# A change to a kernel

A Trainium2 kernel in Tile. Each change is traced through the code before it is run; then its result is given, and at the end why.

## The inputs

From the reference program:

~~~python
kernel_name = 'mk_adj_preln_d4_adj_128_7f21da'
~~~

The reference program's inputs, by name, type and shape:

~~~text
x: float32 [2708, 128]
adj: float32 [2708, 2708]
L0_gnn_weight: float32 [128, 128]
L0_gnn_att_src: float32 [1, 128]
L0_gnn_att_dst: float32 [1, 128]
L1_gnn_weight: float32 [128, 128]
L2_gnn_W_n: float32 [128, 128]
L2_gnn_b_n: float32 [128]
L2_gnn_W_c: float32 [128, 128]
L2_gnn_b_c: float32 [128]
L2_gnn_gamma: float32 [128]
L2_gnn_beta: float32 [128]
L3_gnn_W: float32 [128, 128]
L3_gnn_a: float32 [1, 256]
~~~

## The kernel

This version passes the check below. Parts that the changes do not touch are left out, as marked.

~~~python
from contextlib import ExitStack, contextmanager
import concourse.bass as bass
import concourse.tile as tile
from concourse import mybir
from concourse.masks import make_identity
from concourse._compat import with_exitstack
F32 = mybir.dt.float32
BF16 = mybir.dt.bfloat16
I32 = mybir.dt.int32
U8 = mybir.dt.uint8
F8 = mybir.dt.float8e4
F32R = mybir.dt.float32r
# ... lines 13 to 16 left out
def binary(
# ... lines 18 to 21 left out
    adj: bass.AP,
    adj_t: bass.AP,
    w0: bass.AP,
    att_src: bass.AP,
    att_dst: bass.AP,
    w1: bass.AP,
    w_n: bass.AP,
    b_n: bass.AP,
    w_c: bass.AP,
    b_c: bass.AP,
    gamma: bass.AP,
    beta: bass.AP,
    w3: bass.AP,
    a3: bass.AP,
    out: bass.AP,
):
    nc = tc.nc
    P = 128
    N, D = x.shape
    assert D == P
    T = -(-N // P)
    TF = N // P
    NPAD = T * P
    TAIL = N - TF * P
# ... lines 46 to 49 left out
    E0 = [(c, min(c + 512, N)) for c in range(0, N, 512)]
    TILES = [range(c // P, min(c // P + 4, T)) for c, _ in E0]
    NB = len(E0)
    CUT = 3 * 512
# ... lines 54 to 56 left out
    def cols(t):
        return slice(t * P, (t + 1) * P)
    def vcols(t):
        return slice(t * P, t * P + rows(t))
    def tiles_of(b):
        return slice(TILES[b][0], TILES[b][-1] + 1)
    def spans(b):
        lo = E0[b][0]
        return slice(lo, lo + len(TILES[b]) * P)
    nc.scalar.preload_act_table_set("natural_log_exp_and_others")
    dram = ctx.enter_context(tc.tile_pool(name="dram", bufs=1, space=bass.MemoryType.DRAM))
    const = ctx.enter_context(tc.tile_pool(name="const", bufs=1))
    big = ctx.enter_context(tc.tile_pool(name="big", bufs=1))
    small = ctx.enter_context(tc.tile_pool(name="small", bufs=2))
    ps_acc = ctx.enter_context(tc.tile_pool(name="ps_acc", bufs=1, space=bass.MemoryType.PSUM))
    ps = ctx.enter_context(tc.tile_pool(name="ps", bufs=2, space=bass.MemoryType.PSUM))
    def bank():
        return ps.tile([P, 512], F32, tag="bank", name="bank")
    def acc_bank(b):
        return ps_acc.tile([P, 512], F32, tag=f"acc{b}", name=f"acc{b}")
    adj8_d = dram.tile([NPAD, N], F8, name="adj8_d")
    adjt8_d = dram.tile([N, N], U8, name="adjt8_d")
    xs = big.tile([P, T, D], F32, name="xs")
    nc.vector.memset(xs[:, TF:, :], 0.0)
    for t0 in range(0, TF, 4):
        t1 = min(t0 + 4, TF)
        nc.sync.dma_start(
            xs[:, t0:t1, :], x[t0 * P : t1 * P, :].rearrange("(t p) d -> p t d", p=P)
        )
    nc.sync.dma_start(xs[:TAIL, TF, :], x[TF * P :, :])
    ident = const.tile([P, P], F32, name="ident")
    make_identity(nc, ident)
    ones = const.tile([P, P], F32, name="ones")
    nc.gpsimd.memset(ones, 1.0)
    neg_half = const.tile([P, T], F32, name="neg_half")
    nc.gpsimd.memset(neg_half, -0.5)
    def load(name, shape, src, queue):
        t = const.tile(shape, F32, name=name)
        queue.dma_start(t, src)
        return t
    def vectors(name, vs, queue):
        row = const.tile([len(vs), P], F32, name=name + "_r")
        for i, v in enumerate(vs):
            queue.dma_start(row[i : i + 1, :], v.rearrange("(o p) -> o p", o=1))
        p = bank()
        nc.tensor.transpose(p[:, : len(vs)], row, ident[: len(vs), : len(vs)])
        t = const.tile([P, len(vs)], F32, name=name)
# ... lines 104 to 110 stand in the diff
        t = const.tile([P, P], F32, name=name)
        nc.vector.tensor_copy(t, p[:, :P])
        return t
    def with_scores(name, w_rhs, w_lhs, pair):
        e = const.tile([P, P + 2], F32, name=name)
        nc.vector.tensor_copy(e[:, :P], w_rhs)
        p = bank()
# ... lines 118 to 126 stand in the diff
        s = small.tile([P, T], F32, tag="isq", name="isq")
        nc.vector.tensor_scalar_add(s[:, :n], src, add)
        nc.gpsimd.tensor_tensor(dst, s[:, :n], neg_half[:, :n], ALU.pow)
    st = big.tile([P, T, 6], F32, name="st")
    mv = big.tile([P, T, 2], F32, name="mv")
    rstd = big.tile([P, T], F32, name="rstd")
    shift = big.tile([P, T], F32, name="shift")
    def layernorm(b, dst, factor=None):
        ts = tiles_of(b)
        for t in TILES[b]:
            nc.vector.bn_stats(st[:, t, :], xs[:, t, :])
            nc.vector.bn_aggr(mv[:, t, :], st[:, t, :])
        inv_sqrt(rstd[:, ts], mv[:, ts, 1], 1e-5)
        if factor is not None:
            nc.vector.tensor_mul(rstd[:, ts], rstd[:, ts], factor[:, ts])
        nc.vector.scalar_tensor_tensor(shift[:, ts], mv[:, ts, 0], -1.0, rstd[:, ts], ALU.mult, ALU.mult)
        for q, t in enumerate(TILES[b]):
            nc.scalar.activation(
                dst[:, q, :], xs[:, t, :], AF.Relu, bias=shift[:, t : t + 1], scale=rstd[:, t : t + 1]
            )
    def turned(p, src, b):
        for q in range(len(TILES[b])):
            nc.tensor.transpose(p[:, cols(q)], src[:, q, :], ident)
    def turned_flat(p, src, b):
        for q in range(len(TILES[b])):
            nc.tensor.transpose(p[:, cols(q)], src[:, cols(q)], ident)
    def evacuate(b, dst, acc):
        w = E0[b][1] - E0[b][0]
# ... lines 155 to 160 left out
    deg = const.tile([P, T], F32, name="deg")
    nc.gpsimd.memset(deg, 0.0)
    odd = const.tile([P, T], F32, name="odd")
    nc.gpsimd.memset(odd, 0.0)
    dis = const.tile([P, T], F32, name="dis")
# ... lines 166 to 168 left out
    adjt8 = graph.tile([P, T, N], F8, name="adjt8")
    nc.gpsimd.memset(adjt8[:, TF, :].bitcast(I32), 0)
    streaming = ExitStack()
    stream = streaming.enter_context(tc.tile_pool(name="stream", bufs=4))
    def fill(src, t):
        a = stream.tile([P, N], F32, tag="a", name="a")
        if rows(t) < P:
            nc.gpsimd.memset(a, 0.0)
        nc.sync.dma_start(a[: rows(t), :], src[t * P : t * P + rows(t), :])
# ... lines 178 to 188 stand in the diff
        latest = traced[-1]
        yield
        start = next(k for k in reversed(range(len(traced))) if traced[k] is latest) + 1
        before_it = {}
        for k, ins in enumerate(traced):
            if k >= start and ins.engine in before_it:
                tc.add_manual_dep(
                    ins,
                    before_it[ins.engine].name,
                    mybir.DependencyInfo(mybir.DependencyClass.NoSync, mybir.DependencyReason.DATA),
                    reason="in_order",
                )
            before_it[ins.engine] = ins
    edge_pool = tc.tile_pool(name="edge", bufs=2, side="right")
    edge = edge_pool.__enter__()
    hw_last = edge.tile([P, 2, P], F32, tag="hw_last", name="hw_last", bufs=1)
    with ExitStack() as s0:
        l0 = s0.enter_context(tc.tile_pool(name="l0", bufs=1))
        hw = l0.tile([P, T, P], F32, name="hw")
        acc_d = l0.tile([P, N], F32, name="acc_d")
        esw = l0.tile([P, T, 2, 2], F32, name="esw")
        nc.vector.memset(esw, 0.0)
        es = l0.tile([P, T], F32, name="es")
        sg = l0.tile([P, T], F32, name="sg")
        one_hot = l0.tile([P, 2, 2], F32, name="one_hot")
# ... lines 214 to 253 stand in the diff
                o = lo if values.shape[-1] == N else lo - h * CUT
                nc.tensor.matmul(
                    den[32 * g : 32 * g + 2, : hi - lo],
                    weights[:, h, :],
                    values[:, o : o + hi - lo],
                    start=g not in begun,
                    stop=last,
                )
                begun.add(g)
        def numerators(stationary, tau, b, first, last):
            lo, hi = E0[b]
            o = lo - (b // 3) * CUT
# ... lines 266 to 314 stand in the diff
    ys = mid.enter_context(tc.tile_pool(name="ys", bufs=1, reuse_waits="tile"))
    y_hi = ys.tile([P, T, P], F32R, tag="y_hi", name="y_hi")
    y_lo = ys.tile([P, T, P], F32R, tag="y_lo", name="y_lo")
    cast = mid.enter_context(tc.tile_pool(name="cast", bufs=3, reuse_waits="tile"))
    def normed():
        return cast.tile([P, 4, P], F32, tag="y", name="y", bufs=2)
    def halves(hi, lo, src, b):
        ts = tiles_of(b)
        n = len(TILES[b])
        nc.vector.tensor_copy(hi[:, ts, :], src[:, :n, :])
        nc.vector.tensor_sub(lo[:, ts, :], src[:, :n, :], hi[:, ts, :].bitcast(F32))
    def ln_stats(b):
        ts = tiles_of(b)
        for t in TILES[b]:
            nc.vector.bn_stats(st[:, t, :], xs[:, t, :])
        for t in TILES[b]:
            nc.vector.bn_aggr(mv[:, t, :], st[:, t, :])
        inv_sqrt(rstd[:, ts], mv[:, ts, 1], 1e-5)
    def ln_scale(b, factor=None):
        ts = tiles_of(b)
        if factor is not None:
            nc.vector.tensor_mul(rstd[:, ts], rstd[:, ts], factor[:, ts])
        nc.vector.scalar_tensor_tensor(shift[:, ts], mv[:, ts, 0], -1.0, rstd[:, ts], ALU.mult, ALU.mult)
    def ln_apply(b, dst):
        for q, t in enumerate(TILES[b]):
            nc.scalar.activation(
                dst[:, q, :], xs[:, t, :], AF.Relu, bias=shift[:, t : t + 1], scale=rstd[:, t : t + 1]
# ... lines 342 to 349 left out
    def to_row(b, acc, eng):
        lo, hi = E0[b]
        (nc.scalar.copy if eng is nc.scalar else nc.vector.tensor_copy)(row_b[:, lo:hi], acc[:, : hi - lo])
    PASSES = ([0, 1, 2, 3], [4, 5])
    first_p, second_p = PASSES
    PHASES = [first_p, second_p, first_p, second_p]
    SLOTS = 4 * T
    width = [sum(E0[b][1] - E0[b][0] for b in p) / 512 for p in PHASES]
    TICK = [sum(width[: k // T]) * T + width[k // T] * (k % T) for k in range(SLOTS)]
    due = [[] for _ in range(SLOTS)]
    def put(tick, f, *args):
        k = max(k for k in range(SLOTS) if TICK[k] <= tick or k == 0)
        due[k].append((tick, len(due[k]), f, args))
    h2 = {}
    deg1 = const.tile([P, T], F32, name="deg1")
    rdeg = const.tile([P, T], F32, name="rdeg")
    rdeg_t = const.tile([T, P], F32, name="rdeg_t")
    rdeg_d = dram.tile([NPAD], F32, name="rdeg_d")
    bias = const.tile([P, 1], F32, name="bias")
    den_sb = edge.tile([66, 512], F32, tag="den_sb", name="den_sb", bufs=1)
    rden = small.tile([P, 4, 2, 3], F32, tag="rden", name="rden", bufs=1)
    st2 = small.tile([P, NB, 6], F32, tag="st2", name="st2", bufs=1)
    tot = small.tile([P, 8], F32, tag="tot", name="tot", bufs=1)
    zs, y0 = {}, {}
    def turn0(b):
        zs[b] = p = bank()
        turned_flat(p, row_b[:, spans(b)], b)
    def add0(b):
        p = zs.pop(b)
        for q, t in enumerate(TILES[b]):
            r = rows(t)
            nc.vector.scalar_tensor_tensor(
                xs[:r, t, :], p[:r, cols(q)], rden[:r, q, b // 3, b % 3 : b % 3 + 1], xs[:r, t, :], ALU.mult, ALU.add
# ... lines 383 to 387 left out
    def halves0(b):
        halves(y_hi, y_lo, y0.pop(b), b)
    def ahead(t):
        late[t] = fill(adj_t, t)
    def degrees():
        nc.vector.scalar_tensor_tensor(rdeg, deg, 0.0, deg, ALU.is_equal, ALU.add)
        nc.vector.reciprocal(rdeg, rdeg)
        p = bank()
        nc.tensor.transpose(p[:T, :P], rdeg, ident)
        nc.vector.tensor_copy(rdeg_t, p[:T, :P])
        nc.sync.dma_start(rdeg_d.rearrange("(t p) -> t p", p=P), rdeg_t)
        nc.vector.tensor_add(bias, vecs[:, 0:1], vecs[:, 1:2])
# ... lines 400 to 407 stand in the diff
        v = a.bitcast(F8)[:, : k * w].rearrange("p (q i) -> p q i", q=k)
        n = min(k, T - k * g)
        o = 0 if base else base
        nc.sync.dma_start(
            v[:, :n, o : o + end - base],
            adj8_d[k * g * P : (k * g + n) * P, base:end].rearrange("(q p) i -> p q i", p=P),
        )
        for q in range(n):
            groups[base, k * g + q] = v[:, q, o : o + end - base]
    def cast_engine(k):
# ... lines 418 to 420 left out
        elif phase == 3:
            by_act = t % 3 != 2
        elif phase == 1:
# ... lines 424 to 427 left out
    def prepare(k):
# ... lines 429 to 431 left out
        base, end = E0[PHASES[phase][0]][0], E0[PHASES[phase][-1]][1]
        if phase < 2:
            tiles_m[k] = rounded(adjt8[:, t, :], base, end, cast_engine(k))
        else:
            tiles_m[k] = rounded(groups[base, t], 0, end - base, cast_engine(k))
    def add_own(k):
# ... lines 438 to 440 left out
        base, end = E0[PHASES[phase][0]][0], E0[PHASES[phase][-1]][1]
        own = vcols(t)
        if base <= own.start < end:
            r = rows(t)
            o = slice(own.start - base, own.stop - base)
            m = tiles_m[k]
            nc.vector.tensor_add(m[:r, o], m[:r, o].bitcast(F32), ident[:r, :r])
    sums_of = {}
    def add_products(k, blocks, pop=True):
        phase, t = divmod(k, T)
        parts = (y_hi, y_lo) if phase < 2 else (h2_hi, h2_lo)
        base = E0[PHASES[phase][0]][0]
        if (phase, blocks[0]) not in sums_of:
            for b in blocks:
                sums_of[phase, b] = acc_bank(b)
        for b in blocks:
            lo, hi = E0[b]
            for i, part in enumerate(parts):
                nc.tensor.matmul(
                    sums_of[phase, b][:, : hi - lo],
                    part[:, t, :],
                    tiles_m[k][:, lo - base : hi - base],
# ... lines 463 to 465 left out
    def weigh1(b):
        zs[b] = p = bank()
        for q in range(len(TILES[b])):
            nc.tensor.matmul(
                p[:, cols(q)], row_b[:, spans(b)][:, cols(q)], w1_sb, start=True, stop=True
            )
    def relu1(b):
        p = zs.pop(b)
        y0[b] = o = lay.tile([P, 4, P], F32, tag="o", name="o", bufs=1)
        for q, t in enumerate(TILES[b]):
            r = rows(t)
            nc.scalar.activation(o[:r, q, :], p[:r, cols(q)], AF.Relu, scale=dis[:r, t : t + 1])
    def add1(b):
        o = y0.pop(b)
        n = len(TILES[b])
        f = [t for t in TILES[b] if t < TF]
        full = slice(f[0], f[-1] + 1)
        nc.vector.tensor_add(xs[:, full, :], xs[:, full, :], o[:, : len(f), :])
        if len(f) < n:
            nc.vector.tensor_add(xs[:TAIL, TF, :], xs[:TAIL, TF, :], o[:TAIL, n - 1, :])
# ... lines 486 to 491 left out
    def turn1(b):
        zs[b] = p = bank()
        turned(p, h2.pop(b), b)
    def copy1(b):
        p = zs.pop(b)
        w = len(TILES[b]) * P
        y0[b] = hT = lay.tile([P, 512], F32, tag="hT", name="hT2")
        nc.scalar.copy(hT[:, :w], p[:, :w])
# ... lines 500 to 506 left out
    def mean2(b):
        lo, hi = E0[b]
        w = hi - lo
        agg = lay.tile([P, 512], F32, tag="hT", name="agg")
# ... lines 511 to 513 left out
        nc.tensor.matmul(p[:, :w], wn_t, agg[:, :w], start=True, stop=True)
    def add2(b):
        lo, hi = E0[b]
        w = hi - lo
        nc.vector.tensor_add(row_b[:, lo:hi], row_b[:, lo:hi], zs.pop(b)[:, :w])
        nc.vector.bn_stats(st2[:, b, :], row_b[:, lo:hi])
    unchecked = list(range(T))
    proofs = []
    def fetch_check(pool, tag, queue):
        t = unchecked.pop(0)
        a = pool.tile([P, N], F32, tag=tag, name="chk")
        r = rows(t)
        proofs.append(
            lambda: nc.vector.scalar_tensor_tensor(
                a[:r], a[:r], 1.0, a[:r], ALU.is_equal, ALU.not_equal, accum_out=odd[:r, t : t + 1]
            )
        )
        return queue.dma_start(a[:r, :], adj_t[t * P : t * P + r, :])
    def check():
        return proofs.pop(0)()
    rdeg_row = []
    def load_rdeg():
        rdeg_row.append(stream.tile([P, N], F32, tag="a", name="rdeg_row"))
        nc.sync.dma_start(rdeg_row[0], rdeg_d[:N].partition_broadcast(P))
    def store_t(g):
        n = min(4, TF - 4 * g)
# ... lines 540 to 543 left out
        if 4 * g + n == TF:
            nc.sync.dma_start(adjt8_d[TF * P :, :], adjt8[:TAIL, TF, :].bitcast(U8))
    with in_order():
        nc.gpsimd.memset(den_sb, 0.0)
        nc.gpsimd.memset(row_b[:, N:], 0.0)
        nc.vector.tensor_scalar_add(deg1, deg, 1.0)
        inv_sqrt(dis, deg1, 1e-8)
        for t in LATE[:3]:
            ahead(t)
        prepare(0)
        def last_numerators(b):
            for t in (T - 2, T - 1):
                numerators(hw_last[:, t - T + 2, :], taus[t], b, False, t == T - 1)
        last_numerators(0)
        for g in range(3):
            nc.vector.tensor_copy(den_sb[32 * g : 32 * g + 2, :], den[32 * g : 32 * g + 2, :])
        to_row(0, accs[0], nc.scalar)
        last_numerators(1)
        dent = bank()
        for q in range(4):
            nc.tensor.transpose(dent[:, q * 66 : (q + 1) * 66], den_sb[:, cols(q)], ident[:66, :66])
# ... lines 565 to 568 left out
        to_row(1, accs[1], nc.scalar)
# ... lines 570 to 573 left out
        convert(LATE[0], late[LATE[0]])
        ahead(LATE[3])
# ... lines 576 to 578 left out
        to_row(2, accs[2], nc.scalar)
# ... lines 580 to 584 left out
        to_row(3, accs[3], nc.scalar)
        halves0(0)
        last_numerators(5)
        convert(LATE[1], late[LATE[1]])
        ahead(LATE[4])
        to_row(4, accs[4], nc.vector)
        to_row(5, accs[5], nc.vector)
# ... lines 592 to 594 left out
        h2_hi = lay.tile([P, T, P], F32R, tag="h2_hi", name="h2_hi", bufs=1)
        h2_lo = lay.tile([P, T, P], F32R, tag="h2_lo", name="h2_lo", bufs=1)
        put(0, norm0, 1)
        put(4, halves0, 1)
        for b in range(2, NB):
            o = 16 * b - 28
            put(o, turn0, b)
            put(o, add0, b)
            put(o + 4, ln_stats, b)
# ... lines 604 to 612 stand in the diff
            eng = nc.vector if b % 2 else nc.scalar
            put(b_tick - 0.1 if b in first_p else l2_tick - 0.1, lambda b, e: to_row(b, sums_of[b // 4, b], e), b, eng)
            o = b_tick + 3 + 14 * b
            for after, f in (
                (0, weigh1), (1, relu1), (6, add1), (7.5, ln_stats), (13, norm1), (17, halves1),
                (17, turn1), (18, copy1), (20, centre1), (22, bias1),
            ):
                put(o + after, f, b)
        put(b_tick + 2, load_group, 0, 0)
        put(b_tick + 4, load_group, 0, 1)
# ... lines 623 to 634 stand in the diff
        NTAIL2 = 3
        for k in range(SLOTS):
            prepare(k + 2)
            if 0 < k < SLOTS - 1:
                add_own(k + 1)
            if k < SLOTS - NTAIL2:
                add_products(k, PHASES[k // T])
            for _, _, f, args in sorted(due[k], key=lambda d: d[:2]):
                f(*args)
        for b in second_p:
# ... lines 645 to 647 left out
            if b != second_p[0]:
                add2(second_p[0])
        add2(second_p[-1])
# ... lines 651 to 654 left out
    nc.vector.bn_aggr(tot[:, 0:2], st2)
    inv_sqrt(tot[:, 4:5], tot[:, 1:2], 1e-5)
    nc.vector.tensor_mul(tot[:, 5:6], vecs[:, 2:3], tot[:, 4:5])
    nc.vector.scalar_tensor_tensor(tot[:, 2:3], tot[:, 0:1], -1.0, tot[:, 5:6], ALU.mult, ALU.mult)
    nc.vector.tensor_add(tot[:, 6:7], tot[:, 2:3], vecs[:, 3:4])
# ... lines 660 to 670 left out
    def iota(name, shape, pattern, mult, base=0):
        o = const3.tile(shape, F32, name=name)
        nc.gpsimd.iota(o, pattern, base=base, channel_multiplier=mult, allow_small_or_imprecise_dtypes=True)
# ... lines 674 to 682 left out
    others = iota("others", [P, T], [[P, T]], -1, base=P - 1)
    nc.vector.tensor_scalar_add(others[:, TF:], others[:, TF:], float(TAIL - P))
# ... lines 685 to 690 left out
    before = const_op("before", [P, P], ts_, lane, part, None, ALU.is_gt, dtype=BF16)
# ... lines 692 to 694 left out
    nc.vector.tensor_tensor(ge_v, part.to_broadcast([P, NV]), ge_v, ALU.is_ge)
# ... lines 696 to 723 left out
    pick_b = const3.tile([P, NB, NB], BF16, name="pick_b")
# ... lines 725 to 761 left out
    def diagonal(b):
        for q, t in enumerate(TILES[b]):
            r = rows(t)
            own = tabs.tile([P, P], BF16, tag="own", name="own", bufs=4)
            nc.vector.scalar_tensor_tensor(
                own[:r, :r], row_b[:r, vcols(t)], r_of[:r, t : t + 1], before[:r, :r], ALU.is_ge, ALU.mult,
                accum_out=tied[:r, t : t + 1],
# ... lines 769 to 772 left out
    def ranks(b):
        for t in TILES[b]:
# ... lines 775 to 784 left out
            else:
                ts_(
                    bits[:r, : t * P], row_b[:r, : t * P], r_of[:r, t : t + 1], None, ALU.is_gt, ALU.add,
                    accum_out=rowsum[:r, t : t + 1],
# ... lines 789 to 795 left out
    def refresh(b):
        lo, hi = E0[b]
        n = len(TILES[b])
        ts = tiles_of(b)
# ... lines 800 to 816 left out
    def project(b):
        n = len(TILES[b])
        ts = tiles_of(b)
        p = acc_bank(2 + b % 2)
        turned(p, h3s.pop(b), b)
        hT = tabs.tile([P, 512], F32, tag="hT", name="hT")
        nc.scalar.copy(hT[:, : n * P], p[:, : n * P])
        xw = tabs.tile([P, 4, P], F32, tag="xw", name="xw")
        for half in range(0, n, 2):
            p = bank()
            us = slice(ts.start + half, ts.start + half + 2)
            pv = p[:, : 2 * (P + 2)].rearrange("p (t w) -> p t w", w=P + 2)
# ... lines 829 to 874 left out
    nc.scalar.activation(r_low, r_of, AF.Exp, scale=0.01)
# ... lines 876 to 993 left out
    ahead = row("ahead")
# ... lines 995 to 1047 left out
    at = row("at", T)
# ... lines 1049 to 1116 left out
    nc.scalar.activation(sig, c_tab, AF.Exp, scale=0.99)
# ... lines 1118 to 1168 left out
    scale = small.tile([P, T], F32, tag="scale", name="scale")
    nc.vector.scalar_tensor_tensor(scale, deg, 0.0, r_exp, ALU.not_equal, ALU.mult)
    cast = ctx.enter_context(tc.tile_pool(name="wide", bufs=3, side="right", reuse_waits="tile"))
    slot = ctx.enter_context(tc.tile_pool(name="slot", bufs=1, reuse_waits="tile"))
    last = ctx.enter_context(tc.tile_pool(name="last", bufs=2, reuse_waits="tile"))
# ... lines 1174 to 1252 left out
    def weigh(s, lo, hi):
        if s not in waiting:
            waiting[s] = last.tile([P, N], F32, tag="e", name="e", bufs=3)
        pin(
            nc.vector.scalar_tensor_tensor(
                waiting[s][:, lo:hi], row_b[:, lo:hi], sig[:, s : s + 1], lns[s][:, lo:hi], ALU.max, ALU.mult
            )
        )
    for s in range(NE):
# ... lines 1262 to 1303 left out
        if s >= NE - 3:
            for t in range(2 * (s - NE + 3), 2 * (s - NE + 4)):
                soon[t] = plan.tile([P, N], U8, tag="g8", name="a8", bufs=6)
                pin(nc.scalar.dma_start(soon[t], adjt8_d[cols(t), :]))
    for lo, hi in E0[3:]:
        invert(NE - 1, lo, hi)
        weigh(NE - 1, lo, hi)
    for b in range(NB):
        spread_value(NE - 2, b)
    lp.close()
    a8 = {}
    fin = ctx.enter_context(tc.tile_pool(name="fin", bufs=1, reuse_waits="tile"))
# ... lines 1316 to 1318 left out
    proof = ctx.enter_context(tc.tile_pool(name="proof", bufs=1, reuse_waits="tile"))
    n_soon = len(soon)
    for t0 in range(n_soon, T, 4):
        n = min(4, TF - t0)
        a8[t0] = fin.tile([P, 4, N], F8, name=f"a8_{t0}")
        nc.sync.dma_start(
            a8[t0][:, :n, :].bitcast(U8), adjt8_d[t0 * P : (t0 + n) * P, :].rearrange("(q p) i -> p q i", p=P)
        )
    assert n < 4
    nc.gpsimd.memset(a8[t0][:, n, :].bitcast(I32), 0)
    nc.sync.dma_start(a8[t0][:TAIL, n, :].bitcast(U8), adjt8_d[TF * P :, :])
    ready, held = {}, {}
    def rows_of(t):
# ... lines 1332 to 1334 left out
        return a8[t - q][:, q, :]
    def copied(b, acc, eng):
        held[b] = yT = work.tile([P, 512], F32, tag="yT", name="yT")
        w = E0[b][1] - E0[b][0]
# ... lines 1339 to 1344 left out
    def scaled(b):
        n = len(TILES[b])
        y = work.tile([P, 4, P], F32, tag="h2", name="y")
        nc.vector.tensor_tensor(
            y[:, :n, :],
            held.pop(b)[:, : n * P].rearrange("p (t d) -> p t d", d=P),
            scale[:, tiles_of(b), None].to_broadcast([P, n, P]),
# ... lines 1352 to 1354 left out
    def add3(b):
        p = held.pop(b)
        t0 = TILES[b][0]
        f = len([t for t in TILES[b] if t < TF])
        nc.vector.tensor_add(
            xs[:, t0 : t0 + f, :].rearrange("p t d -> p (t d)"),
            xs[:, t0 : t0 + f, :].rearrange("p t d -> p (t d)"),
            p[:, : f * P],
        )
        nc.sync.dma_start(
            out[t0 * P : (t0 + f) * P, :].rearrange("(t p) d -> p t d", p=P), xs[:, t0 : t0 + f, :]
        )
        if f < len(TILES[b]):
            nc.vector.tensor_add(xs[:TAIL, TF, :], xs[:TAIL, TF, :], p[:TAIL, cols(f)])
            nc.sync.dma_start(out[TF * P :, :], xs[:TAIL, TF, :])
    def prepare3(k):
        if k >= 2 * T:
            return
        half, t = divmod(k, T)
        blocks = PASSES[half]
        by_act = k % 2
        ready[k] = rounded(rows_of(t), E0[blocks[0]][0], E0[blocks[-1]][1], nc.scalar if by_act else nc.vector)
    def add_tile(accs, k, blocks):
        t = k % T
        base = E0[PASSES[k // T][0]][0]
        for b in blocks:
            lo, hi = E0[b]
            for i, half in enumerate((f_hi, f_lo)):
                nc.tensor.matmul(
                    accs[b][:, : hi - lo],
                    half[:, t, :],
                    ready[k][:, lo - base : hi - base],
                    start=t == 0 and i == 0,
# ... lines 1388 to 1393 stand in the diff
        prepare3(0)
        prepare3(1)
        for b in range(NB):
            spread_value(NE - 1, b)
            to_row(b, ys_acc[b], nc.scalar)
            held[b] = row_b[:, spans(b)]
            if b in (2, 4):
                turn3(b // 2 - 1)
                scaled(b // 2 - 1)
        accs = {}
        stages = {}
        for b in range(2, NB):
            stages.setdefault(4 * b - 7, []).append(lambda b=b: turn3(b))
            stages.setdefault(4 * b - 6, []).append(lambda b=b: scaled(b))
        for b in first_p:
            stages.setdefault(T + 1 + 4 * b, []).append(lambda b=b: copied(b, accs[b], nc.scalar if b % 2 else nc.vector))
            stages.setdefault(T + 3 + 4 * b, []).append(lambda b=b: turn3(b))
            stages.setdefault(T + 4 + 4 * b, []).append(lambda b=b: add3(b))
        odd_all = small.tile([P, 1], F32, tag="odd_all", name="odd_all")
        def verdict():
            assert not proofs and not unchecked
            nc.vector.tensor_reduce(odd_all, odd, AX.X, ALU.add)
            held["odd"] = p = bank()
            nc.tensor.matmul(p[:1, :1], odd_all, ones[:, 0:1], start=True, stop=True)
        stages.setdefault(T + 1, []).append(verdict)
        stages.setdefault(T + 2, []).append(
            lambda: ts_(flag, held.pop("odd")[:1, :1], 0.0, None, ALU.is_gt)
        )
        for k in range(2 * T):
            prepare3(k + 2)
            if k in (0, T):
                for b in PASSES[k // T]:
# ... lines 1426 to 1435 stand in the diff
        for b in second_p:
            for k in range(2 * T - NTAIL3, 2 * T):
                add_tile(accs, k, [b])
            copied(b, accs[b], nc.vector if b % 2 else nc.scalar)
            if b > second_p[0]:
                turn3(b - 1)
                add3(b - 1)
        turn3(b)
        add3(b)
@with_exitstack
def general(
# ... lines 1447 to 1449 left out
    adj: bass.AP,
    adj_t: bass.AP,
    w0: bass.AP,
    att_src: bass.AP,
    att_dst: bass.AP,
    w1: bass.AP,
    w_n: bass.AP,
    b_n: bass.AP,
    w_c: bass.AP,
    b_c: bass.AP,
    gamma: bass.AP,
    beta: bass.AP,
    w3: bass.AP,
    a3: bass.AP,
    out: bass.AP,
):
    nc = tc.nc
    P = 128
    N, D = x.shape
    T = -(-N // P)
    TF = N // P
    NPAD = T * P
    TAIL = N - TF * P
    E0 = [(c, min(c + 512, N)) for c in range(0, N, 512)]
    TILES = [range(c // P, min(c // P + 4, T)) for c, _ in E0]
    NB = len(E0)
    def rows(t):
        return min(P, N - t * P)
    def cols(t):
        return slice(t * P, (t + 1) * P)
    dram = ctx.enter_context(tc.tile_pool(name="g_dram", bufs=1, space=bass.MemoryType.DRAM))
    keep = ctx.enter_context(tc.tile_pool(name="g_keep", bufs=1))
    rot = ctx.enter_context(tc.tile_pool(name="g_rot", bufs=2))
    ps_acc = ctx.enter_context(tc.tile_pool(name="g_acc", bufs=1, space=bass.MemoryType.PSUM))
    ps = ctx.enter_context(tc.tile_pool(name="g_ps", bufs=2, space=bass.MemoryType.PSUM))
    def bank():
        return ps.tile([P, 512], F32, tag="bank", name="bank")
    def accumulators():
        return [ps_acc.tile([P, 512], F32, tag=f"acc{b}", name=f"acc{b}") for b in range(NB)]
    def wide(name):
        return keep.tile([P, NPAD], F32, name=name)
    ident = keep.tile([P, P], F32, name="g_ident")
    make_identity(nc, ident)
# ... lines 1493 to 1496 left out
    xs = keep.tile([P, T, D], F32, name="g_xs")
    nc.vector.memset(xs[:, TF:, :], 0.0)
    nc.sync.dma_start(xs[:, :TF, :], x[: TF * P, :].rearrange("(t p) d -> p t d", p=P))
    nc.sync.dma_start(xs[:TAIL, TF, :], x[TF * P :, :])
    hn = keep.tile([P, T, D], F32, name="g_hn")
    hs = keep.tile([P, T, P + 2], F32, name="g_hs")
    hT, yT, row_a, row_b = (wide("g_" + n) for n in ("hT", "yT", "row_a", "row_b"))
    for w in (yT, row_a, row_b):
        nc.vector.memset(w, 0.0)
    deg = keep.tile([P, T], F32, name="g_deg")
    nc.vector.memset(deg, 0.0)
    def load(name, src):
        t = keep.tile([P, P], F32, name=name)
        nc.sync.dma_start(t, src)
        return t
    def vectors(name, vs):
        row = keep.tile([len(vs), P], F32, name=name + "_r")
        for i, v in enumerate(vs):
            nc.sync.dma_start(row[i : i + 1, :], v.rearrange("(o p) -> o p", o=1))
        p = bank()
        nc.tensor.transpose(p[:, : len(vs)], row, ident[: len(vs), : len(vs)])
        t = keep.tile([P, len(vs)], F32, name=name)
        nc.vector.tensor_copy(t, p[:, : len(vs)])
        return t
    def transposed(name, w):
        p = bank()
        nc.tensor.transpose(p[:, :P], w, ident)
        t = keep.tile([P, P], F32, name=name)
        nc.vector.tensor_copy(t, p[:, :P])
        return t
    def with_scores(name, w_rhs, w_lhs, pair):
        e = keep.tile([P, P + 2], F32, name=name)
        nc.vector.tensor_copy(e[:, :P], w_rhs)
        p = bank()
        nc.tensor.matmul(p[:, :2], w_lhs, pair, start=True, stop=True)
        nc.vector.tensor_copy(e[:, P:], p[:, :2])
        return e
    w0_sb = load("g_w0", w0)
    w1_sb = load("g_w1", w1)
    wn_t = transposed("g_wn_t", load("g_wn", w_n))
    wc_t = transposed("g_wc_t", load("g_wc", w_c))
    w3_sb = load("g_w3", w3)
    att = vectors("g_att", (att_src[0], att_dst[0]))
    a3s = vectors("g_a3s", (a3[0, :P], a3[0, P:]))
    vecs = vectors("g_vecs", (b_n, b_c, gamma, beta))
    w0_ext = with_scores("g_w0_ext", transposed("g_w0_t", w0_sb), w0_sb, att)
    w3_ext = with_scores("g_w3_ext", w3_sb, transposed("g_w3_t", w3_sb), a3s)
    def inv_sqrt(dst, src, add):
        n = src.shape[-1]
        s = rot.tile([P, T], F32, tag="isq", name="isq")
        nc.vector.tensor_scalar_add(s[:, :n], src, add)
        nc.gpsimd.tensor_tensor(dst, s[:, :n], neg_half[:, :n], ALU.pow)
    def layernorm():
        mv = rot.tile([P, T, 2], F32, tag="mv", name="mv", bufs=1)
        for t in range(T):
            st = rot.tile([P, 6], F32, tag="st", name="st")
            nc.vector.bn_stats(st, xs[:, t, :])
            nc.vector.bn_aggr(mv[:, t, :], st)
        rstd = rot.tile([P, T], F32, tag="rstd", name="rstd", bufs=1)
        inv_sqrt(rstd, mv[:, :, 1], 1e-5)
        shift = rot.tile([P, T], F32, tag="shift", name="shift", bufs=1)
        nc.vector.scalar_tensor_tensor(shift, mv[:, :, 0], -1.0, rstd, ALU.mult, ALU.mult)
        for t in range(T):
            nc.scalar.activation(
                hn[:, t, :], xs[:, t, :], AF.Relu, bias=shift[:, t : t + 1], scale=rstd[:, t : t + 1]
            )
        for t in range(T):
            p = bank()
            nc.tensor.transpose(p[:, :P], hn[:, t, :], ident)
            nc.vector.tensor_copy(hT[:, cols(t)], p[:, :P])
# ... lines 1567 to 1582 left out
    def product(moving, stationary):
        accs = accumulators()
# ... lines 1585 to 1605 left out
    def tau(t, squared):
# ... lines 1607 to 1651 left out
    bias = keep.tile([P, 1], F32, name="g_bias")
# ... lines 1653 to 1676 left out
    for s in range(T):
# ... lines 1678 to 1682 left out
        accs = product(lambda k: fetch(adj_t, k), density)
# ... lines 1684 to 1707 left out
def kernel_body(tc, *args):
    nc = tc.nc
    with tc.tile_pool(name="verdict", bufs=1) as verdict:
# ... lines 1711 to 1720 left out
def kernel(**inputs):
# ... lines 1722 to 1729 left out
    for name in _INS:
        a = _np.ascontiguousarray(inputs[name])
        arrays[f"in_{name}_dram"] = a
        args.append(nc.dram_tensor(f"in_{name}_dram", a.shape, _mybir.dt.from_np(a.dtype), kind="ExternalInput").ap())
    for i, (shape, dtype) in enumerate(_OUTS):
        dt = _mybir.dt.from_np(_np.dtype(dtype))
        args.append(nc.dram_tensor(f"out_{i}_dram", shape, dt, kind="ExternalOutput").ap())
# ... lines 1737 to 1741 left out
~~~

## The check

Each version is built for the chip and then run in the instruction-level simulator with its race detector on. The run must end, and the outputs must be finite and agree with the reference within bounds. A version can fail by a data race, a semaphore race, a deadlock, NaN or inf, wrong values, a read of memory that it has not written, or a refusal by the build. The simulator fills memory that was never written with NaN and refuses most reads of bytes that still belong to an earlier tile. Tile gives a tile its slot at its first write; tiles of one tag take their slots in the order in which the code first writes them, while other ready work may be reordered; a deadlock over slots is found when the kernel is built.

## Change 1, to the kernel above

~~~diff
--- before.py
+++ after.py
@@ -104,7 +104,9 @@
         nc.vector.tensor_copy(t, p[:, : len(vs)])
         return t
     w0_sb = load("w0_sb", [P, P], w0, nc.scalar)
-    att = vectors("att", (att_src[0], att_dst[0]), nc.scalar)
+    att_r = const.tile([2, P], F32, name="att_r")
+    for i, v in enumerate((att_src[0], att_dst[0])):
+        nc.scalar.dma_start(att_r[i : i + 1, :], v.rearrange("(o p) -> o p", o=1))
     def transposed(name, w):
         p = bank()
         nc.tensor.transpose(p[:, :P], w, ident)
@@ -118,9 +120,6 @@
         nc.tensor.matmul(p[:, :2], w_lhs, pair, start=True, stop=True)
         nc.vector.tensor_copy(e[:, P:], p[:, :2])
         return e
-    w0_ext = with_scores("w0_ext", transposed("w0_t", w0_sb), w0_sb, att)
-    d_spread = const.tile([P, P], F32, name="d_spread")
-    nc.vector.tensor_copy(d_spread, w0_ext[:, P + 1 : P + 2].to_broadcast([P, P]))
     row_b = big.tile([P, NPAD], F32, name="row_b")
     def inv_sqrt(dst, src, add):
         n = src.shape[-1]
@@ -178,11 +177,10 @@
         return a
     def convert(t, a):
         return nc.scalar.activation(adjt8[: rows(t), t, :], a[: rows(t), :], AF.Sign, saturate=False)
-    FIRST_T = [0, 1, 2, 3]
-    EARLY = [4, 5, 6, 7, 8, 9, TF]
-    LATE = [t for t in range(T) if t not in FIRST_T + EARLY]
-    AFTER = {4 + 2 * i: t for i, t in enumerate(EARLY)}
-    SUMMED = [t for t in range(T - 2) if t % 2 == 0]
+    EARLY = [0, 1, 2, 3, 4, 5, 6, 7, 8, TF]
+    LATE = [t for t in range(T) if t not in EARLY]
+    AFTER = {2 + 2 * i: t for i, t in enumerate(EARLY)}
+    SUMMED = [t for t in range(T - 2) if t % 3 == 1]
     @contextmanager
     def in_order():
         traced = nc.cur_bb.bb.instructions
@@ -214,40 +212,54 @@
         nc.vector.memset(one_hot, 0.0)
         for i in range(2):
             nc.vector.memset(one_hot[:, i, i : i + 1], 1.0)
-        done = 0
-        ahead_a = {t: fill(adj_t, t) for t in FIRST_T}
-        for b in range(NB):
+        hs, hTs, exts = {}, {}, {}
+        taus, tiles_a = {}, {}
+        accs = {}
+        begun = set()
+        def stats(b):
+            for t in TILES[b]:
+                nc.vector.bn_stats(st[:, t, :], xs[:, t, :])
+            for t in TILES[b]:
+                nc.vector.bn_aggr(mv[:, t, :], st[:, t, :])
+            inv_sqrt(rstd[:, tiles_of(b)], mv[:, tiles_of(b), 1], 1e-5)
+        def normalised(b):
+            ts = tiles_of(b)
+            nc.vector.scalar_tensor_tensor(shift[:, ts], mv[:, ts, 0], -1.0, rstd[:, ts], ALU.mult, ALU.mult)
+            hs[b] = h = l0.tile([P, 4, P], F32, tag="hn", name="hn", bufs=2)
+            for q, t in enumerate(TILES[b]):
+                nc.scalar.activation(
+                    h[:, q, :], xs[:, t, :], AF.Relu, bias=shift[:, t : t + 1], scale=rstd[:, t : t + 1]
+                )
+        def turn_h(b):
+            hTs[b] = p = bank()
+            turned(p, hs.pop(b), b)
+        def copy_h(b):
             w = len(TILES[b]) * P
-            h = l0.tile([P, 4, P], F32, tag="hn", name="hn", bufs=2)
-            layernorm(b, h)
-            p = bank()
-            turned(p, h, b)
-            hT = l0.tile([P, 512], F32, tag="hT", name="hT", bufs=2)
-            nc.vector.tensor_copy(hT[:, :w], p[:, :w])
-            p = acc_bank(b % 2)
+            p, hTs[b] = hTs[b], l0.tile([P, 512], F32, tag="hT", name="hT", bufs=2)
+            nc.vector.tensor_copy(hTs[b][:, :w], p[:, :w])
+        def project0(b):
+            w = len(TILES[b]) * P
+            hT = hTs.pop(b)
+            p = acc_bank(3)
             nc.tensor.matmul(p[:, :w], d_spread, hT[:, :w], start=True, stop=True)
             nc.scalar.activation(row_b[:, spans(b)], p[:, :w], AF.Exp, scale=0.8)
             for half in range(0, len(TILES[b]), 2):
-                p = acc_bank(2 + done % 2)
-                done += 1
+                p = acc_bank(4 + half // 2)
                 ts = slice(TILES[b][half], TILES[b][half] + 2)
                 pv = p[:, : 2 * (P + 2)].rearrange("p (t w) -> p t w", w=P + 2)
+                exts[b, half] = pv
                 for q in range(2):
                     nc.tensor.matmul(pv[:, q, :], hT[:, cols(half + q)], w0_ext, start=True, stop=True)
                 nc.scalar.activation(es[:, ts], pv[:, :, P], AF.Exp)
                 nc.scalar.activation(sg[:, ts], pv[:, :, P], AF.Exp, scale=-0.8)
+            for i in range(2):
+                nc.gpsimd.tensor_copy(esw[:, tiles_of(b), i, i], es[:, tiles_of(b)])
+        def values0(b):
+            for half in range(0, len(TILES[b]), 2):
+                ts = slice(TILES[b][half], TILES[b][half] + 2)
                 nc.vector.tensor_tensor(
-                    hw[:, ts, :], pv[:, :, :P], es[:, ts, None].to_broadcast([P, 2, P]), ALU.mult
+                    hw[:, ts, :], exts.pop((b, half))[:, :, :P], es[:, ts, None].to_broadcast([P, 2, P]), ALU.mult
                 )
-            if 0 < b <= len(FIRST_T):
-                t = FIRST_T[b - 1]
-                tc.keep_in_program_order(convert(t, ahead_a[t]))
-        for i in range(2):
-            nc.gpsimd.tensor_copy(esw[:, :, i, i], es)
-        nc.gpsimd.tensor_copy(hw_last, hw[:, T - 2 :, :])
-        accs = [acc_bank(b) for b in range(NB)]
-        den = bank()
-        begun = set()
         def den_sums(weights, values, h, last=False):
             for g in range(3):
                 lo, hi = E0[3 * h + g]
@@ -266,49 +278,93 @@
             nc.tensor.matmul(
                 accs[b][:, : hi - lo], stationary, tau[b // 3][:, o : o + hi - lo], start=first, stop=last
             )
-        taus = {}
-        for t in range(T):
-            a = fill(adj, t)
-            taus[t] = []
-            for h, (h0, h1) in enumerate(((0, CUT), (CUT, N))):
-                tau = edge.tile([P, h1 - h0], F32, tag=f"tau{h}", name=f"tau{h}")
-                taus[t].append(tau)
+        def weights0(t, h):
+            h0, h1 = ((0, CUT), (CUT, N))[h]
+            tau = edge.tile([P, h1 - h0], F32, tag=f"tau{h}", name=f"tau{h}")
+            taus.setdefault(t, []).append(tau)
+            nc.vector.scalar_tensor_tensor(
+                tau, row_b[:, h0:h1], sg[:, t : t + 1], tiles_a[t][:, h0:h1], ALU.max, ALU.mult
+            )
+            if t == SUMMED[0]:
+                nc.vector.tensor_scalar_mul(acc_d[:, h0:h1], tau, es[:, t : t + 1])
+            elif t in SUMMED:
                 nc.vector.scalar_tensor_tensor(
-                    tau, row_b[:, h0:h1], sg[:, t : t + 1], a[:, h0:h1], ALU.max, ALU.mult
+                    acc_d[:, h0:h1], tau, es[:, t : t + 1], acc_d[:, h0:h1], ALU.mult, ALU.add
                 )
-                if t == SUMMED[0]:
-                    nc.vector.tensor_scalar_mul(acc_d[:, h0:h1], tau, es[:, t : t + 1])
-                elif t in SUMMED:
-                    nc.vector.scalar_tensor_tensor(
-                        acc_d[:, h0:h1], tau, es[:, t : t + 1], acc_d[:, h0:h1], ALU.mult, ALU.add
-                    )
-                if t < T - 2:
-                    for b in range(3 * h, 3 * h + 3):
-                        numerators(hw[:, t, :], taus[t], b, t == 0, False)
-                if t not in SUMMED:
-                    den_sums(esw[:, t], tau, h, t == T - 1 and h == 1)
-                if t == SUMMED[-1] + 1:
-                    den_sums(one_hot, acc_d, h)
+        def products0(t, h):
+            if t < T - 2:
+                for b in range(3 * h, 3 * h + 3):
+                    if b not in accs:
+                        accs[b] = acc_bank(b)
+                    numerators(hw[:, t, :], taus[t], b, t == 0, False)
+            if t not in SUMMED:
+                den_sums(esw[:, t], taus[t][h], h, t == T - 1 and h == 1)
+            if t == SUMMED[-1] + 1:
+                den_sums(one_hot, acc_d, h)
+        def counted0(t):
             a8 = l0.tile([P, N], F8, tag="a8", name="a8", bufs=2)
-            tc.keep_in_program_order(
-                nc.scalar.activation(a8, a, AF.Sign, accum_out=deg[:, t : t + 1], saturate=False)
-            )
+            nc.scalar.activation(a8, tiles_a[t], AF.Sign, accum_out=deg[:, t : t + 1], saturate=False)
             nc.gpsimd.dma_start(adj8_d[cols(t), :], a8)
             if t in AFTER:
                 u = AFTER[t]
                 convert(u, fill(adj_t, u))
-            if t == 6:
-                w1_sb = load("w1_sb", [P, P], w1, nc.sync)
-                wn_sb = load("wn_sb", [P, P], w_n, nc.sync)
-                wc_sb = load("wc_sb", [P, P], w_c, nc.sync)
-                w3_sb = load("w3_sb", [P, P], w3, nc.sync)
-            if t == 8:
-                a3s = vectors("a3s", (a3[0, :P], a3[0, P:]), nc.sync)
-                vecs = vectors("vecs", (b_n, b_c, gamma, beta), nc.sync)
-            if t == 10:
-                wn_t = transposed("wn_t", wn_sb)
-                wc_t = transposed("wc_t", wc_sb)
-                w3_ext = with_scores("w3_ext", w3_sb, transposed("w3_t", w3_sb), a3s)
+        with in_order():
+            for t in range(4):
+                tiles_a[t] = fill(adj, t)
+            stats(0)
+            p = bank()
+            nc.tensor.transpose(p[:, :2], att_r, ident[:2, :2])
+            att = const.tile([P, 2], F32, name="att")
+            nc.vector.tensor_copy(att, p[:, :2])
+            w0_t = transposed("w0_t", w0_sb)
+            stats(1)
+            normalised(0)
+            w0_ext = with_scores("w0_ext", w0_t, w0_sb, att)
+            d_spread = const.tile([P, P], F32, name="d_spread")
+            nc.vector.tensor_copy(d_spread, w0_ext[:, P + 1 : P + 2].to_broadcast([P, P]))
+            stats(2)
+            normalised(1)
+            turn_h(0)
+            copy_h(0)
+            den = bank()
+            for i in range(NB):
+                if i + 1 < NB:
+                    turn_h(i + 1)
+                if i:
+                    values0(i - 1)
+                if i + 1 < NB:
+                    copy_h(i + 1)
+                if i > 2:
+                    weights0(i - 3, 0)
+                if i + 2 < NB:
+                    normalised(i + 2)
+                if i + 3 < NB:
+                    stats(i + 3)
+                project0(i)
+                if i > 2:
+                    products0(i - 3, 0)
+            values0(NB - 1)
+            nc.gpsimd.tensor_copy(hw_last, hw[:, T - 2 :, :])
+            for t in range(T):
+                if t > 3:
+                    tiles_a[t] = fill(adj, t)
+                for h in range(2):
+                    if t > 2 or h:
+                        weights0(t, h)
+                        products0(t, h)
+                counted0(t)
+                if t == 6:
+                    w1_sb = load("w1_sb", [P, P], w1, nc.sync)
+                    wn_sb = load("wn_sb", [P, P], w_n, nc.sync)
+                    wc_sb = load("wc_sb", [P, P], w_c, nc.sync)
+                    w3_sb = load("w3_sb", [P, P], w3, nc.sync)
+                if t == 10:
+                    a3s = vectors("a3s", (a3[0, :P], a3[0, P:]), nc.sync)
+                    vecs = vectors("vecs", (b_n, b_c, gamma, beta), nc.sync)
+                if t == 13:
+                    wn_t = transposed("wn_t", wn_sb)
+                    wc_t = transposed("wc_t", wc_sb)
+                    w3_ext = with_scores("w3_ext", w3_sb, transposed("w3_t", w3_sb), a3s)
     streaming.close()
     stream = mid.enter_context(tc.tile_pool(name="stream2", bufs=3, reuse_waits="tile"))
     late = {t: None for t in LATE}
@@ -400,8 +456,11 @@
     tiles_m = {}
     groups = {}
     WIDE = 16
-    def load_group(base, g):
-        a = stream.tile([P, N], F32, tag="a", name="a")
+    def load_group(base, g, tag=None):
+        if tag:
+            a = ys.tile([P, N], F32, tag=tag, name="a")
+        else:
+            a = stream.tile([P, N], F32, tag="a", name="a")
         k = WIDE if base else 4
         end = N if base else E0[first_p[-1]][1]
         w = end - base if base else N
@@ -604,9 +663,9 @@
             put(o + 8, norm0, b)
             put(o + 16, halves0, b)
         for i, t in enumerate(LATE[2:]):
-            put(2 + 8 * i, lambda t: convert(t, late[t]), t)
+            put(2 + 7 * i, lambda t: convert(t, late[t]), t)
             if i + 5 < len(LATE):
-                put(2 + 8 * i, ahead, LATE[i + 5])
+                put(2 + 7 * i, ahead, LATE[i + 5])
         put(56, degrees)
         b_tick, l2_tick, l2b_tick = TICK[T], TICK[2 * T], TICK[3 * T]
         for b in range(NB):
@@ -623,12 +682,11 @@
         put(b_tick + 6, load_rdeg)
         for g in range(2, 6):
             put(l2_tick + 16 * (g - 1) - 8, load_group, 0, g)
-        put(l2_tick + 4 * 18, load_group, E0[second_p[0]][0], 0)
+        put(l2_tick + 1, load_group, E0[second_p[0]][0], 0, "y_hi")
         put(l2_tick + 4 * 20, load_group, E0[second_p[0]][0], 1)
-        at = [24, 44, 62, 71, 80, 89, 100]
-        for i, o in enumerate(at):
-            put(l2_tick + (at[i - 2] + 0.5 if i > 1 else 2 + 4 * i), fetch_check, ys, ("y_hi", "y_lo")[i % 2], nc.sync)
-            put(l2_tick + o, check)
+        for i in range(5):
+            put(l2_tick + 2 + 20 * i, fetch_check, ys, "y_lo", nc.sync)
+            put(l2_tick + 16 + 20 * i, check)
         for b in first_p:
             put(l2b_tick + 1 + 6 * b, mean2, b)
             put(l2b_tick + 5 + 6 * b, add2, b)
@@ -1388,6 +1446,7 @@
                     stop=t == T - 1 and i == 1,
                 )
     NTAIL3 = 3
+    CHECKED3 = [4, 6, 9, 11, 14, 16, 19]
     with in_order():
         fetch_check(proof, "slot", nc.sync)
         nc.gpsimd.memset(row_b[:, N:], 0.0)
@@ -1426,10 +1485,10 @@
                     accs[b] = acc_bank(b)
             if k < 2 * T - NTAIL3:
                 add_tile(accs, k, PASSES[k // T])
-            if 2 < k < T and k % 3 == 2 and proofs:
+            if k in CHECKED3:
                 check()
                 if unchecked:
-                    fetch_check(slot if k % 2 else proof, "slot", nc.sync)
+                    fetch_check(proof if CHECKED3.index(k) % 2 else slot, "slot", nc.sync)
             for f in stages.pop(k, ()):
                 f()
         assert not proofs and not unchecked and not stages
~~~

### Trace

1. Hunks in order.
 - `att` becomes the row tile `att_r` [2,128], loaded early. `w0_ext` and `d_spread` move down.
 - `FIRST_T` goes; `EARLY`, `LATE`, `AFTER` and `SUMMED` change.
 - The layer-0 loops become `stats`, `normalised`, `turn_h`, `copy_h`, `project0`, `values0`, `weights0`, `products0` and `counted0` inside `in_order`. They use tags `hn`, `hT`, `tau0/1`, `a8`, `a`, PSUM tags `bank` and `acc0..5`.
 - `load_group` gains a tag and may use `y_hi`.
 - Late conversions are spaced 7 ticks, not 8.
 - Layer 2 makes five adjacency checks on `y_lo` instead of seven.
 - Layer 3 checks at `CHECKED3`.

2. Sizes. NB is 6 and the pairwise projection needs even tile counts. `WIDE = 16` blocks of N-2048 bytes must fit in 4N bytes, so N ≤ 2730. Hence T = 22, TF = 21, and `TILES[5]` is 20..21. N itself is 2708, by the shape of `x` in the inputs.

3. Are the moved names written before use? `att_r` is filled by two scalar-queue DMAs, then transposed with `ident[:2, :2]` and copied to `att`. Then come `w0_t`, `w0_ext` and `d_spread`, all before the first `project0(0)`. Closures find them as locals of `binary` by then. `w3_sb` loads at t=6, `a3s` at t=10, and `w3_ext` is built at t=13. All sources exist.

4. Do the norm tiles turn over? Before the loop: stats 0, 1, 2, normalised 0, 1, turn 0, copy 0. Trip 0 turns 1, copies 1, normalises 2, makes stats 3 and projects 0. `hn` has two slots: h2 takes h0's, already read by `turn_h(0)`. Trip 1 copies hT2 into hT0's slot, last read in `project0(0)` on trip 0. Trip 3 normalises 5 with stats from trip 2. Trip 5 turns nothing and projects 5. Every wait points backward in the code.

5. Do the projection banks clash with the sums? `project0` uses acc3, acc4, acc5. Trip 3 allocates only `accs[0..2]`, since h=0. acc4/acc5 of block i-1 are read by `values0(i-1)` before `project0(i)` writes new tiles there. Block 5 has two tiles, so only half=0, and `values0(5)` pops just that. `accs[3..5]` are created at t=0, h=1, after the final `values0`. No open sum shares these banks with a projection.

6. Could `den` hold both `bank` slots up? It is called early but first written at `products0(0, 0)` on trip 3. `turn_h(4)` comes before, and its reader `copy_h(4)` has already been traced. On trip 4 `turn_h(5)` takes the remaining slot. Later transposes each copy out before the next. One slot always comes free.

7. Is `den` started correctly? Tile 0 is not in `SUMMED`, so h=0 starts g=0,1,2 at full 512 width in partitions 0, 32 and 64, three different quadrants. The Trainium skill's PSUM page has a start clear written-bits only in the quadrants written, so the groups are independent. h=1 then adds within those columns. `SUMMED` is 1,4,...,19; tile 1 initialises both halves of `acc_d`, and tile 20 adds `acc_d` through `one_hot` after weights 19. Tile 21 (21 % 3 = 0) gives the last stop. Each tile counts once.

8. Are weights early enough and not overwritten? Trip 3 runs `weights0(0,0)` over `row_b[:, 0:1536]`, written by projections 0..2. `hw`, `sg` and `es` for tile 0 come from block 0, whose `values0(0)` ran on trip 1. `esw` for block 0 is copied on gpsimd from SBUF to SBUF, which is legal, and it is copied before `products0(0,0)`. `tau0` has two slots: t=2 reuses t=0's, read on trip 3. The later loop skips h=0 for t ≤ 2, so no product is repeated. At the end tiles 20 and 21 hold both slots for `last_numerators`, which use the copied `hw_last`.

9. Does the stream ring stall? Four slots hold adj 0..3. At t=2 the fill of adj_t 0 takes adj 0's slot, after `counted0(0)`. At t=4 adj 4 takes adj 1's slot. `AFTER` keys run 2,4,...,20, and key 20 is tile 21, so every `EARLY` tile converts. Waits again point to earlier code.

10. Are late tiles converted in time? `LATE` is 9..20. Tiles 9 and 10 convert in the prologue, tile 11+i at tick 2+7i. Tile 11 is at slot 0, needed by `prepare(11)` in slot 9. Tile 16 is at tick 37, slot 9, needed in slot 14. Tile 20 is at tick 65, slot 16, needed in slot 18. Three stream slots suffice, since each conversion precedes the next `ahead`. Where `store_t` is called is left out; tiles 11 to 18 now convert later than before, so that is not settled here.

11. Is `y_hi` free at `l2_tick + 1`? That is slot 44 after its products; phase 1 last read `y_hi` in slot 43. With N=2708 the tile needs 10832 bytes of the 11264-byte slot, and the group uses 16*660 = 10560. It is first read by `prepare(66)` in slot 64. The second group loads at +80, also slot 64, after tiles 20 and 21 were prepared in slot 63. It closes.

12. Do the `y_lo` checks alternate? Fetches are at +2,22,42,62,82 and checks at +16,36,56,76,96. Each check precedes the next fetch; tick 96 falls in phase 3, slot 72 of 88. One slot serves.

13. Does the check count add up? Layer 2 drops from seven to five. Layer 3 formerly had chances at 5,8,11,14,17,20 guarded by `proofs`; now seven unguarded ones end at k=19, before `verdict` at 23. The total closes if the old layer used five of its six chances, which the guard allows. The fetches between the layers are left out. Pool alternation slot, proof, slot fits both one and two outstanding proofs.

14. Weighing. No printed line yields a fault. The riskiest new accesses are the early tau products beside projections; they close because `accs` is created per half and `values0(i-1)` precedes `project0(i)`. The check count and the place of `store_t` remain as unseen risks. The forecast is a pass.

Verdict before the run: it passes the check (chance of passing: 77 in 100).

### Result

The version passed the check.

## Why change 1 passed

A near version read memory that it had not written, or went out of bounds:

~~~text
RuntimeError: Attempt to read data for sbuf tensor adjt8_115 (id: 21) accessed memory that's uninitialized
~~~

From that version to this one:

~~~diff
--- before.py
+++ after.py
@@ -664,7 +664,7 @@
             put(o + 16, halves0, b)
         for i, t in enumerate(LATE[2:]):
-            put(2 + 8 * i, lambda t: convert(t, late[t]), t)
+            put(2 + 7 * i, lambda t: convert(t, late[t]), t)
             if i + 5 < len(LATE):
-                put(2 + 8 * i, ahead, LATE[i + 5])
+                put(2 + 7 * i, ahead, LATE[i + 5])
         put(56, degrees)
         b_tick, l2_tick, l2b_tick = TICK[T], TICK[2 * T], TICK[3 * T]
~~~

The place that could break most easily is the conversion of the last late tile. `put` files work into the slot with the largest `TICK[k] <= tick`. Phase 0 has four full blocks, so its slots are 4 ticks apart. In each slot `prepare(k + 2)` runs before the due functions.

`LATE` is now 9..20, so `LATE[2:]` holds ten tiles and tile 20 has i=9. With `put(2 + 7 * i, ...)` it falls at tick 65, slot 16, two slots before `prepare(20)` in slot 18.

The near version's `2 + 8 * i` gives tick 74, which is slot 18. There `prepare(20)` reads `adjt8[:, 20, :]` first and the conversion is traced after it. No other printed line fills that row. The message names the tensor, `adjt8_115`, and calls the memory "uninitialized"; it names neither the row nor the reader, and these follow from the slots above. With spacing 8, tile 19 (tick 66, slot 16, needed in slot 17) still just holds, so tile 20 is the only late one.

The kernel before the change used 8 safely. Its `LATE` was 10..20, so tile 20 had i=8, tick 66 and slot 16. The order in the code decides: a read traced before its write gets no dependency on that write.

On a chip. No chip run of this version is shown, and a pass in the simulator leaves that open.

The trace in hindsight. The forecast was right. Step 10 decided it: it placed tile 20 at tick 65, slot 16, against its need in slot 18.

Step 11 is false in "after tiles 20 and 21 were prepared in slot 63". `prepare(64)` handles tile 20 in slot 62, and only tile 21 (`prepare(65)`) falls in slot 63. The conclusion stands.

Step 13 rested on left-out fetches and on an assumed five of six old chances. The pass settles it, since `verdict` asserts `not proofs and not unchecked`. The pass also settles, for the simulator, step 10's doubt about `store_t`, whose calls are left out.

To carry over. When a change adds a tile to a list whose work is spaced by a fixed tick, recompute the last tile's slot and compare it with the slot whose `prepare` reads it, counting that `prepare` runs ahead of the slot's due work.
